# A change to a kernel

A Trainium2 kernel in Tile for eight cores. Each change is traced through the code before it is run; then its result is given, and at the end why.

## The inputs

From the reference program:

~~~python
kernel_name = 'mk_seq_postln_d1_jaxref_r8_15ba76'
_drawn_inputs = setup_float32
def setup_float32(seed: int=0):
    np.random.seed(seed)
    _w = jnp.asarray
    def _L0_attn_setup():
        import jax, jax.numpy as jnp
        import numpy as np
        D_MODEL = 256
        N_HEADS = 16
        SEQ_LEN = 256
        BATCH = 2
        BIAS_MAX = 8.0
        def alibi_bias(n_heads, seq_len, dtype):
            pos = jnp.arange(1 - seq_len, 1, dtype=dtype)
            m = jnp.arange(1, n_heads + 1, dtype=dtype) * (BIAS_MAX / n_heads)
            slopes = 1.0 / 2.0 ** m
            return pos[None, :] * slopes[:, None]
        key = jax.random.key(0)
        k1, k2, k3 = jax.random.split(key, 3)
        s = 1.0 / np.sqrt(D_MODEL)
        x = jax.random.normal(k1, (BATCH, SEQ_LEN, D_MODEL), dtype=jnp.float32)
        Wqkv = jax.random.normal(k2, (3 * D_MODEL, D_MODEL), dtype=jnp.float32) * s
        b_qkv = jnp.zeros((3 * D_MODEL,), dtype=jnp.float32)
        Wout = jax.random.normal(k3, (D_MODEL, D_MODEL), dtype=jnp.float32) * s
        b_out = jnp.zeros((D_MODEL,), dtype=jnp.float32)
        return {'x': x, 'Wqkv': Wqkv, 'b_qkv': b_qkv, 'Wout': Wout, 'b_out': b_out}
    _L0_attn_in = _L0_attn_setup()
    def _L0_ffn_setup():
        import jax, jax.numpy as jnp
        import numpy as np
        TOP_K = 8
        key = jax.random.key(0)
        k0, k1, k2, k3, k4 = jax.random.split(key, 5)
        B, S, H = (1, 128, 256)
        E, I = (64, 96)
        return {'hidden_states': jax.random.normal(k0, (B, S, H), dtype=jnp.float32), 'gate_w': jax.random.normal(k1, (E, H), dtype=jnp.float32) * 0.02, 'w1': jax.random.normal(k2, (E, H, I), dtype=jnp.float32) * 0.02, 'w3': jax.random.normal(k3, (E, H, I), dtype=jnp.float32) * 0.02, 'w2': jax.random.normal(k4, (E, I, H), dtype=jnp.float32) * 0.02}
    _L0_ffn_in = _L0_ffn_setup()
    _d = {'L0_attn_x': _L0_attn_in['x'], 'L0_attn_Wqkv': _L0_attn_in['Wqkv'], 'L0_attn_b_qkv': _L0_attn_in['b_qkv'], 'L0_attn_Wout': _L0_attn_in['Wout'], 'L0_attn_b_out': _L0_attn_in['b_out'], 'L0_ffn_gate_w': _L0_ffn_in['gate_w'], 'L0_ffn_w1': _L0_ffn_in['w1'], 'L0_ffn_w3': _L0_ffn_in['w3'], 'L0_ffn_w2': _L0_ffn_in['w2']}
    _x0 = _d['L0_attn_x']
    _d['L0_attn_x'] = jax.random.normal(jax.random.fold_in(jax.random.key(0), 1), (2, 512, 256), dtype=_x0.dtype)
    del _x0
    return _d
def setup_float32(seed=0):
    import zlib
    import numpy as np
    out = dict(_drawn_inputs(seed))
    spreads = {'L0_attn_b_qkv': (0.0, 0.1), 'L0_attn_b_out': (0.0, 0.1)}
    factors = {'L0_ffn_gate_w': 8.0, 'L0_ffn_w1': 8.0, 'L0_ffn_w3': 8.0, 'L0_ffn_w2': 8.0}
    for name, (base, spread) in spreads.items():
        noise = np.random.default_rng([zlib.crc32(name.encode()), seed]).standard_normal(out[name].shape)
        drawn = base * np.exp(spread * noise) if base else spread * noise
        out[name] = jnp.asarray(drawn.astype(out[name].dtype))
    for name, factor in factors.items():
        out[name] = (out[name] * factor).astype(out[name].dtype)
    return out
def setup_inputs():
    return {k: jnp.asarray(v).astype(jnp.bfloat16) for k, v in setup_float32(0).items()}
~~~

## The kernel

This version passes the check below. Lines that stand in the diff are not repeated here, as marked.

~~~python
# ... lines 1 to 3 stand in the diff
import concourse.bass as bass
AF = mybir.ActivationFunctionType
ALU = mybir.AluOpType
AX = mybir.AxisListType
BF = mybir.dt.bfloat16
F32 = mybir.dt.float32
I32 = mybir.dt.int32
GROUPS = [list(range(8))]
BHEADS = 8
LIM = 67.0
STEP = 8.0
PIECES = [(0, 3), (1, 2)]
BLK = [[(0, 0, 64, 0), (1, 64, 32, 32), (2, 96, 32, 32), (3, 128, 32, 32)], [(0, 0, 64, 0), (1, 64, 64, 0), (2, 128, 32, 32)]]
DIAG = [[0, 128], [64, 128]]
DEN_MIN = float(np.exp(-64.0))
def input_shard_spec():
    r8 = ("core_a", "core_b", "hbm")
    return {
        "L0_attn_x": ("core_a", None, None),
        "L0_ffn_w1": (r8, None, None),
        "L0_ffn_w3": (r8, None, None),
        "L0_ffn_w2": (r8, None, None),
    }
def _consts():
    bf = ml_dtypes.bfloat16
    slopes = 2.0 ** (-0.5 * (np.arange(16) + 1))
    ident = np.eye(128, dtype=np.float32)
    al = np.zeros((128, 512), np.float32)
    k = np.arange(512)
    for rg in range(4):
        for r, row in enumerate([k % 128, k % 128, k - k % 128, k - k % 128, np.ones(512), np.ones(512)]):
            al[32 * rg + r] = row
    vw = np.ones((128, 4, 16), np.float32)
    for h in range(BHEADS, 16):
        for kt in range(4):
            vw[:, kt, h] = np.exp(slopes[h] * (128 * kt + np.arange(128) - 256))
    p = np.arange(128)
    mp = np.stack([0.25 * ((p // 16) % 2 == 0), 0.25 * ((p // 16) % 2 == 1)], axis=1)
# ... lines 42 to 47 stand in the diff
    for j in range(4):
        ar = np.zeros((128, 4, 128), np.float32)
        pos = np.concatenate([128 * t + 32 * j + np.arange(32) for t in PIECES[0] + PIECES[1]])
        for h in range(16):
            m, rg, pr = h // 8, (h % 8) // 2, h % 2
            s = slopes[h]
            shi = float(np.float32(s).astype(bf))
            slo = float(np.float32(s - shi).astype(bf))
            off = -s * (pos if h < BHEADS else np.full(128, 256))
            ohi = off.astype(np.float32).astype(bf).astype(np.float64)
            olo = off - ohi
            for r, v in enumerate([shi, slo, shi, slo, ohi, olo]):
                ar[32 * rg + r, 2 * m + pr, :] = v
        mask = (p[:, None] <= 32 * j + np.arange(32)[None, :]).astype(np.float32)
        neg = np.tile(-30000.0 * (1 - mask.T), (4, 1))
        full = -30000.0 * (k[None, :] > pos[:, None])
        perj[j] = np.concatenate([ar[:, 0:2].reshape(128, 256), neg], axis=1)
        slow[j] = np.concatenate([ar.reshape(128, 512), full], axis=1)
    selx = np.zeros((128, 6, 128), np.float32)
    g = np.arange(768)
    for i in range(4):
        for e in range(8):
            selx[32 * i + e] = (g // 96 == e).reshape(6, 128)
    return first, al.astype(bf), perj.astype(bf), slow.astype(bf), selx.reshape(128, 768).astype(bf)
def kernel(tc, ins, outs):
    nc = tc.nc
    x = ins["L0_attn_x"]
    wqkv = ins["L0_attn_Wqkv"]
    bqkv = ins["L0_attn_b_qkv"]
    wout = ins["L0_attn_Wout"]
    bout = ins["L0_attn_b_out"]
    gw = ins["L0_ffn_gate_w"]
    w1, w3, w2 = ins["L0_ffn_w1"], ins["L0_ffn_w3"], ins["L0_ffn_w2"]
    out = outs[0]
    c_first, c_al, c_perj, c_slow, c_selx = _consts()
    d_first = nc.inline_tensor(c_first, name="c_first")
    d_al = nc.inline_tensor(c_al, name="c_al")
# ... lines 85 to 96 stand in the diff
        thr, stp = cst[:, 138:146], cst[:, 146:154]
        vw = cst[:, 154:218].rearrange("p (t h) -> p t h", t=4)
        al = sb.tile([128, 512], BF, name="al")
        wq = sb.tile([128, 6, 256], BF, name="wq")
        xs = sb.tile([128, 4, 256], BF, name="xs")
        xq = sb.tile([128, 256], BF, name="xq")
        cj = sb.tile([128, 384], BF, name="cj")
        ar = cj[:, 0:256].rearrange("p (a c) -> p a c", a=2)
        neg = cj[:, 256:384]
        brow = sb.tile([4, 128], BF, name="brow")
        bvrow = sb.tile([2, 128], BF, name="bvrow")
        wo = sb.tile([128, 2, 256], BF, name="wo")
        bo = sb.tile([128, 256], BF, name="bo")
        gws = sb.tile([64, 256], BF, name="gws")
        w1s = sb.tile([128, 2, 768], BF, name="w1s")
        w3s = sb.tile([128, 2, 768], BF, name="w3s")
        w2s = sb.tile([128, 6, 256], BF, name="w2s")
        selx = sb.tile([128, 6, 128], BF, name="selx")
        zw = sb.tile([128, 512], BF, name="zw")
        warm = sb.tile([128, 1], F32, name="warm")
        nc.vector.memset(zw[:], 0.0)
        nc.vector.memset(warm[:], 0.0)
        nc.scalar.dma_start(out=cst[:], in_=d_first[:, :])
        nc.sync.dma_start(out=xs[:], in_=x[0, :, :].rearrange("(a p) f -> p a f", p=128))
        nc.scalar.dma_start(out=wq[:, 0:2, :], in_=wqkv[0:256, :].rearrange("(a p) f -> p a f", p=128))
        pid = nc.sync.partition_id()
        j = nc.sync.snap(pid % 4)
        nc.scalar.dma_start(out=wq[:, 2:4, :], in_=wqkv[256:512, :].rearrange("(a p) f -> p a f", p=128))
        for i, t in enumerate(PIECES[0] + PIECES[1]):
            nc.sync.dma_start(out=xq[32 * i:32 * i + 32, :], in_=x[0, bass.ds(j * 32 + 128 * t, 32), :])
        nc.scalar.dma_start(out=brow[:], in_=bqkv[0:512].rearrange("(a p) -> a p", p=128))
        nc.scalar.dma_start(out=wq[:, 4:6, :], in_=wqkv[512:768, :].rearrange("(a p) f -> p a f", p=128))
        nc.scalar.dma_start(out=al[:], in_=d_al[:, :])
        nc.sync.dma_start(out=cj[:], in_=d_perj[bass.ds(j, 1), :, :].rearrange("o p f -> p (o f)"))
        nc.scalar.activation(warm[:], warm[:], AF.Exp)
        nc.sync.dma_start(out=wo[:], in_=wout[:, :].rearrange("(a p) f -> p a f", p=128))
        for pr in range(2):
            nc.sync.dma_start(out=bvrow[pr:pr + 1, :].rearrange("o (h d) -> o h d", h=8),
                              in_=bqkv[512:768].rearrange("(o h r d) -> r o h d", o=1, r=2, d=16)[pr])
        nc.sync.dma_start(out=bo[:], in_=bout[:].rearrange("(o f) -> o f", o=1).broadcast_to([128, 256]))
        nc.sync.dma_start(out=gws[:], in_=gw[:, :])
        for kt in range(2):
            nc.sync.dma_start(out=w1s[:, kt, :].rearrange("p (e i) -> p e i", e=8),
                              in_=w1[:, kt * 128:kt * 128 + 128, :].rearrange("e p i -> p e i"))
            nc.sync.dma_start(out=w3s[:, kt, :].rearrange("p (e i) -> p e i", e=8),
                              in_=w3[:, kt * 128:kt * 128 + 128, :].rearrange("e p i -> p e i"))
        nc.sync.dma_start(out=selx[:], in_=d_selx[:, :].rearrange("p (a f) -> p a f", a=6))
        nc.sync.dma_start(out=w2s[:], in_=w2[:, :, :].rearrange("e i h -> (e i) h").rearrange("(a p) h -> p a h", p=128))
        wT = sb.tile([128, 2, 768], BF, name="wT")
        xT = sb.tile([128, 2, 512], BF, name="xT")
        xqT = sb.tile([128, 2, 128], BF, name="xqT")
        woP = sb.tile([128, 2, 256], BF, name="woP")
        woX = sb.tile([128, 2, 2, 128], BF, name="woX")
        gwT = sb.tile([128, 2, 64], BF, name="gwT")
        bias = sb.tile([128, 4], F32, name="bias")
        bv = sb.tile([128, 2], F32, name="bv")
        mpf = sb.tile([128, 2], F32, name="mpf")
        va = sb.tile([128, 4, 16, 17], BF, name="va")
        ones = sb.tile([128, 128], BF, name="ones")
        lnc = sb.tile([128, 2], F32, name="lnc")
        cwx = [sb.tile([64, 8, 4, 32], BF, name=f"cwx{i}") for i in range(2)]
        nc.gpsimd.memset(ones[:], 1.0)
        nc.gpsimd.memset(lnc[:, 0:1], 1e-5)
        nc.gpsimd.memset(lnc[:, 1:2], -0.5)
        nc.gpsimd.tensor_copy(mpf[:], cst[:, 128:130])
        nc.gpsimd.tensor_copy(va[:, :, :, 16:17], vw.unsqueeze(3))
        for i in range(2):
            nc.gpsimd.memset(cwx[i][:], 0.0)
        wp = small([128, 512], F32, "wp")
# ... lines 166 to 204 stand in the diff
                nc.tensor.matmul(qp[:, m, :], lhsT=wT[:, kt, m * 128:m * 128 + 128], rhs=xqT[:, kt, :], start=kt == 0, stop=kt == 1)
# ... lines 206 to 212 stand in the diff
                nc.tensor.matmul(kp[:, m, :], lhsT=wT[:, kt, 256 + m * 128:256 + m * 128 + 128], rhs=xT[:, kt, :], start=kt == 0, stop=kt == 1)
# ... lines 214 to 228 stand in the diff
        np2 = small([128, 512], F32, "nrm")
# ... lines 230 to 251 stand in the diff
            m, rg, pr = h // 8, (h % 8) // 2, h % 2
            rows, rows6 = slice(32 * rg, 32 * rg + 32), slice(32 * rg, 32 * rg + 6)
            first = h % 2 == 0
            for kt, c0, n, q0 in BLK[pc]:
                q = slice(64 * pc + q0, 64 * pc + q0 + n)
                nc.tensor.matmul(st[:, a, c0:c0 + n], lhsT=kT[rows, m, kt * 128:kt * 128 + 128], rhs=qm[rows, m, pr, q],
                                 start=first, stop=False, skip_group_check=True)
                first = False
                if h < BHEADS:
                    nc.tensor.matmul(st[:, a, c0:c0 + n], lhsT=al[rows6, kt * 128:kt * 128 + 128], rhs=ar[rows6, pr, q],
                                     start=False, stop=False, skip_group_check=True)
            for c0 in DIAG[pc]:
                nc.tensor.matmul(st[:, a, c0:c0 + 32], lhsT=neg[rows, :], rhs=cst[rows, rows], start=False, stop=True, skip_group_check=True)
        def score_step(i):
            pc, i4 = i // 4, i % 4
            st = big([128, 2, 512], F32, "st")
# ... lines 268 to 282 stand in the diff
            nc.vector.bn_stats(s6[:], src)
# ... lines 284 to 328 stand in the diff
            tx2 = small([128, 2, 64], BF, "tx1")
            for m in range(2):
                nc.tensor.transpose(tx2[:, m, :], x1l[:, m * 128:m * 128 + 128], cst[0:64, 0:64])
            nc.vector.tensor_copy(x1lT[:], tx2[:])
            lp = small([64, 64], F32, "lp")
# ... lines 334 to 339 stand in the diff
            e2 = wk.tile([64, 64], F32, name="e2")
            zz = wk.tile([64, 4], F32, name="zz")
            cwf = wk.tile([64, 64], F32, name="cwf")
            nc.vector.max(m8[:], lp[:])
            nc.vector.tensor_scalar(zz[:, 0:1], m8[:, 0:1], -0.5, None, ALU.mult)
            nc.scalar.activation(ee[:], lp[:], AF.Tanh, bias=zz[:, 0:1], scale=0.5)
            nc.vector.match_replace(lr[:], m8[:], lp[:], -3.0e38)
            nc.vector.tensor_scalar(lr[:], lr[:], -2.0e38, None, ALU.is_le)
            nc.vector.tensor_scalar(e2[:], ee[:], -1.0, 1.0, ALU.mult, ALU.add)
            nc.vector.reciprocal(e2[:], e2[:])
            nc.vector.scalar_tensor_tensor(ee[:], ee[:], 1.0, e2[:], ALU.add, ALU.mult, accum_out=zz[:, 1:2])
# ... lines 351 to 411 stand in the diff
            def gu(pc, mt):
                p = big([128, 2, 512], F32, "gu")
                for wi, wsb in enumerate((w1s, w3s)):
                    for kt in range(2):
                        nc.tensor.matmul(p[:, wi, :], lhsT=wsb[:, kt, mt * 128:mt * 128 + 128], rhs=xT_all[pc][:, :, kt, :],
                                         start=kt == 0, stop=kt == 1)
                nc.scalar.activation(gs[pc][:, mt, :], p[:, 0, :], AF.Silu)
                nc.vector.tensor_tensor(gs[pc][:, mt, :], gs[pc][:, mt, :], p[:, 1, :], ALU.mult)
            def cwbc(pc):
                for i in range(3):
                    p = big([128, 2, 512], F32, "cwp")
                    for b in range(2):
                        mt = 2 * i + b
                        rows = slice(32 * (mt % 4), 32 * (mt % 4) + 32)
                        nc.tensor.matmul(p[:, b, :], lhsT=selx[rows, mt, :], rhs=cwR[pc][rows, :, :], start=True, stop=True)
# ... lines 427 to 473 stand in the diff
~~~

## The check

Each version is built for the chip and then run in the instruction-level simulator with its race detector on. The run must end, and the outputs must be finite and agree with the reference within bounds. A version can fail by a data race, a semaphore race, a deadlock, NaN or inf, wrong values, a read of memory that it has not written, or a refusal by the build. The simulator fills memory that was never written with NaN and refuses most reads of bytes that still belong to an earlier tile. Tile gives a tile its slot at its first write; tiles of one tag take their slots in the order in which the code first writes them, while other ready work may be reordered; a deadlock over slots is found when the kernel is built.

## Change 1, to the kernel above

~~~diff
--- before.py
+++ after.py
@@ -1,3 +1,4 @@
+from contextlib import ExitStack
 import numpy as np
 import ml_dtypes
 from concourse import mybir
@@ -42,6 +43,7 @@
     hind = (p[:, None] // 16 == np.arange(8)[None, :]).astype(np.float32)
     thr = np.tile((4 * (LIM + STEP * np.arange(8))) ** 2, (128, 1))
     stp = np.full((128, 8), -STEP)
+    stp[:, 7] = -1e30
     first = np.concatenate([ident, mp, hind, thr, stp, vw.reshape(128, 64)], axis=1).astype(bf)
     perj = np.zeros((4, 128, 384), np.float32)
     slow = np.zeros((4, 128, 1024), np.float32)
@@ -85,12 +87,19 @@
     d_perj = nc.inline_tensor(c_perj, name="c_perj")
     d_slow = nc.inline_tensor(c_slow, name="c_slow")
     d_selx = nc.inline_tensor(c_selx, name="c_selx")
-    with tc.sbuf_pool(name="sb", bufs=1) as sb, tc.sbuf_pool(name="wk", bufs=3) as wk, \
-            tc.psum_pool(name="pb", bufs=3) as pb, tc.psum_pool(name="psm", bufs=2) as psm:
+    ET = mybir.EngineType
+    with tc.manual_schedule(engines={ET.PE, ET.Activation, ET.DVE, ET.Pool}), tc.sbuf_pool(name="sb", bufs=1) as sb, tc.sbuf_pool(name="wk", bufs=3) as wk, \
+            ExitStack() as phase:
+        pools = {}
+        def psum(nb, ns):
+            phase.close()
+            pools["b"] = phase.enter_context(tc.psum_pool(name="pb", bufs=nb))
+            pools["s"] = phase.enter_context(tc.psum_pool(name="psm", bufs=ns))
+        psum(2, 4)
         def big(shape, dt, name):
-            return pb.tile(shape, dt, name=name, tag="big")
+            return pools["b"].tile(shape, dt, name=name, tag="big")
         def small(shape, dt, name):
-            return psm.tile(shape, dt, name=name, tag="small")
+            return pools["s"].tile(shape, dt, name=name, tag="small")
         cst = sb.tile([128, 218], BF, name="cst")
         ident = cst[:, 0:128]
         hind = cst[:, 130:138]
@@ -166,39 +175,40 @@
         for i in range(5):
             nc.tensor.matmul(wp[:], lhsT=zw[:, 0:128], rhs=zw[:], start=True, stop=True)
         def wsec(sec):
-            t = big([128, 2, 1024], BF, "wtp")
+            t = small([128, 2, 256], BF, "wtp")
             for kt in range(2):
                 for a in range(2):
                     nc.tensor.transpose(t[:, kt, a * 128:a * 128 + 128], wq[:, 2 * sec + a, kt * 128:kt * 128 + 128], ident)
             return t
-        tx = big([128, 2, 1024], BF, "xtp")
+        qf = sb.tile([128, 2, 128], BF, name="qf")
+        qm = sb.tile([128, 2, 2, 128], BF, name="qm")
+        qs = sb.tile([128, 2, 128], BF, name="qs")
+        ks = sb.tile([128, 2, 512], BF, name="ks")
+        kT = sb.tile([128, 2, 512], BF, name="kT")
+        nq = sb.tile([128, 1], BF, name="nq")
+        nq1 = sb.tile([1, 1], BF, name="nq1")
+        rq = sb.tile([128, 8], F32, name="rq")
+        nk = sb.tile([128, 1], F32, name="nk")
+        nk2 = sb.tile([128, 1], F32, name="nk2")
+        viol = sb.tile([128, 8], BF, name="viol")
+        okx = sb.tile([128, 8], F32, name="okx")
+        shf = sb.tile([128, 1], F32, name="shf")
+        tx = small([128, 2, 512], BF, "xtp")
         for kt in range(2):
             for a in range(4):
                 nc.tensor.transpose(tx[:, kt, a * 128:a * 128 + 128], xs[:, a, kt * 128:kt * 128 + 128], ident)
-        nc.scalar.activation(xT[:, 0, :], tx[:, 0, 0:512], AF.Copy)
+        nc.scalar.activation(xT[:, 0, :], tx[:, 0, :], AF.Copy)
+        nc.vector.tensor_copy(xT[:, 1, :], tx[:, 1, :])
+        tq = wsec(0)
+        nc.vector.tensor_copy(wT[:, :, 0:256], tq[:])
         ts2 = small([128, 512], BF, "tsm")
-        nc.vector.tensor_copy(xT[:, 1, :], tx[:, 1, 0:512])
-        tq = wsec(0)
-        nc.vector.tensor_copy(wT[:, :, 0:256], tq[:, :, 0:256])
         for kt in range(2):
             nc.tensor.transpose(ts2[:, kt * 128:kt * 128 + 128], xq[:, kt * 128:kt * 128 + 128], ident)
         nc.tensor.transpose(ts2[:, 256:260], brow[:, :], cst[0:4, 0:4])
         nc.scalar.activation(xqT[:], ts2[:, 0:256].rearrange("p (a f) -> p a f", a=2), AF.Copy)
+        tk = wsec(1)
+        nc.vector.tensor_copy(wT[:, :, 256:512], tk[:])
         nc.vector.tensor_copy(bias[:], ts2[:, 256:260])
-        tk = wsec(1)
-        nc.vector.tensor_copy(wT[:, :, 256:512], tk[:, :, 0:256])
-        qf = sb.tile([128, 2, 128], BF, name="qf")
-        qm = sb.tile([128, 2, 2, 128], BF, name="qm")
-        qs = sb.tile([128, 2, 128], BF, name="qs")
-        ks = sb.tile([128, 2, 512], BF, name="ks")
-        nq = sb.tile([128, 1], BF, name="nq")
-        nq1 = sb.tile([1, 1], BF, name="nq1")
-        rq = sb.tile([128, 8], F32, name="rq")
-        nk = sb.tile([128, 1], F32, name="nk")
-        viol = sb.tile([128, 8], BF, name="viol")
-        okx = sb.tile([128, 8], F32, name="okx")
-        ok = sb.tile([128, 1], F32, name="ok")
-        shf = sb.tile([128, 1], F32, name="shf")
         qp = small([128, 2, 128], F32, "qp")
         for m in range(2):
             for kt in range(2):
@@ -206,7 +216,6 @@
         for m in range(2):
             nc.scalar.activation(qs[:, m, :], qp[:, m, :], AF.Square, bias=bias[:, m:m + 1])
         nc.vector.tensor_tensor(qf[:], qp[:], bias[:, 0:2].unsqueeze(2).broadcast_to([128, 2, 128]), ALU.add)
-        kT = sb.tile([128, 2, 512], BF, name="kT")
         kp = big([128, 2, 512], F32, "kp")
         for m in range(2):
             for kt in range(2):
@@ -214,15 +223,17 @@
         np_ = small([128, 512], F32, "nrm")
         for m in range(2):
             nc.tensor.matmul(np_[:, 8 * m:8 * m + 8], lhsT=qs[:, m, :], rhs=hind, start=True, stop=True)
-        nc.vector.tensor_reduce(nq[:], np_[:, 0:16], AX.X, ALU.max)
-        nc.tensor.matmul(np_[0:1, 16:144], lhsT=nq[:], rhs=ident, start=True, stop=True)
         for m in range(2):
             nc.scalar.activation(ks[:, m, :], kp[:, m, :], AF.Square, bias=bias[:, 2 + m:3 + m])
-        nc.vector.tensor_scalar(kT[:, 0, :], kp[:, 0, :], bias[:, 2:3], None, ALU.add)
-        nc.vector.tensor_reduce(nq1[:], np_[0:1, 16:144], AX.X, ALU.max)
-        nc.tensor.matmul(np_[:, 144:145], lhsT=ones[0:1, :], rhs=nq1[:], start=True, stop=True)
         for pr in range(2):
             nc.vector.tensor_scalar(qm[:, :, pr, :], qf[:], mpf[:, pr:pr + 1], None, ALU.mult)
+        nc.vector.tensor_reduce(nq[:], np_[:, 0:16], AX.X, ALU.max)
+        nc.vector.tensor_scalar(kT[:, 0, :], kp[:, 0, :], bias[:, 2:3], None, ALU.add)
+        tv = wsec(2)
+        nc.tensor.matmul(np_[0:1, 16:144], lhsT=nq[:], rhs=ident, start=True, stop=True)
+        nc.vector.tensor_reduce(nq1[:], np_[0:1, 16:144], AX.X, ALU.max)
+        nc.vector.tensor_copy(wT[:, :, 512:768], tv[:])
+        nc.tensor.matmul(np_[:, 144:145], lhsT=ones[0:1, :], rhs=nq1[:], start=True, stop=True)
         nc.vector.tensor_scalar(nk[:], np_[:, 144:145], 1e-20, None, ALU.add)
         nc.vector.reciprocal(nk[:], nk[:])
         nc.vector.tensor_scalar(rq[:], thr, nk[:], None, ALU.mult)
@@ -230,22 +241,18 @@
         for m in range(2):
             for t in range(4):
                 nc.tensor.matmul(np2[:, 32 * m + 8 * t:32 * m + 8 * t + 8], lhsT=ks[:, m, t * 128:t * 128 + 128], rhs=hind, start=True, stop=True)
-        nk2 = sb.tile([128, 1], F32, name="nk2")
         nc.vector.tensor_reduce(nk2[:], np2[:, 0:64], AX.X, ALU.max)
         nc.vector.tensor_scalar(viol[:], rq[:], nk2[:], None, ALU.is_lt)
         nc.tensor.matmul(np2[:, 64:72], lhsT=ones[:], rhs=viol[:], start=True, stop=True)
         nc.vector.scalar_tensor_tensor(okx[:], np2[:, 64:72], 0.5, stp, ALU.is_gt, ALU.mult, accum_out=shf[:])
-        nc.vector.tensor_scalar(ok[:], okx[:, 7:8], -1.0, None, ALU.is_gt)
         nc.vector.tensor_scalar(kT[:, 1, :], kp[:, 1, :], bias[:, 3:4], None, ALU.add)
-        tv = wsec(2)
-        nc.vector.tensor_copy(wT[:, :, 512:768], tv[:, :, 0:256])
         def vproj(t2):
-            vp = big([128, 2, 512], F32, "vp")
+            vp = small([128, 2, 256], F32, "vp")
             for tt in range(2):
                 t = 2 * t2 + tt
                 for kt in range(2):
-                    nc.tensor.matmul(vp[:, tt, 0:256], lhsT=xT[:, kt, t * 128:t * 128 + 128], rhs=wT[:, kt, 512:768], start=kt == 0, stop=kt == 1)
-                nc.vector.tensor_tensor(va[:, t, :, 0:16], vp[:, tt, 0:256].rearrange("p (h d) -> p h d", h=16),
+                    nc.tensor.matmul(vp[:, tt, :], lhsT=xT[:, kt, t * 128:t * 128 + 128], rhs=wT[:, kt, 512:768], start=kt == 0, stop=kt == 1)
+                nc.vector.tensor_tensor(va[:, t, :, 0:16], vp[:, tt, :].rearrange("p (h d) -> p h d", h=16),
                                         vw[:, t, :].unsqueeze(2).broadcast_to([128, 16, 16]), ALU.mult)
         pT = [sb.tile([128, 16, 160], BF, name=f"pT{i}") for i in range(2)]
         def scores(pc, st, a, h):
@@ -268,15 +275,52 @@
             for hh in range(2):
                 for b in range(2):
                     scores(pc, st[:, :, 160 * hh:160 * hh + 160], b, 4 * i4 + 2 * b + hh)
-            nc.scalar.activation(pT[pc][:, 4 * i4:4 * i4 + 4, :].rearrange("p (b h) c -> p b (h c)", b=2), st[:, :, 0:320], AF.Exp,
-                                 scale=ok[:], bias=shf[:])
+            nc.scalar.activation(pT[pc][:, 4 * i4:4 * i4 + 4, :].rearrange("p (b h) c -> p b (h c)", b=2), st[:, :, 0:320], AF.Exp, bias=shf[:])
         def pv_step(cp, pc, i4):
-            for h in range(4 * i4, 4 * i4 + 4):
-                pr = h % 2
-                for kt, c0, n, q0 in BLK[pc]:
-                    nc.tensor.matmul(cp[64 * pr + q0:64 * pr + q0 + n, h // 2, 0:17], lhsT=pT[pc][:, h, c0:c0 + n], rhs=va[:, kt, h, :],
-                                     start=h < 2 and kt == 0, stop=True, skip_group_check=True)
-        def layernorm(src, dst, n):
+            blks = [(kt, c0 + d, q0 + d) for kt, c0, n, q0 in BLK[pc] for d in range(0, n, 32)]
+            for h0 in range(4 * i4, 4 * i4 + 4, 2):
+                for kt, c0, q0 in blks:
+                    for h in (h0, h0 + 1):
+                        p0 = 64 * (h % 2) + q0
+                        nc.tensor.matmul(cp[p0:p0 + 32, h // 2, 0:17], lhsT=pT[pc][:, h, c0:c0 + 32], rhs=va[:, kt, h, :],
+                                         start=h < 2 and kt == 0, stop=True, skip_group_check=True)
+        x1f = [sb.tile([64, 256], F32, name=f"x1f{i}") for i in range(2)]
+        def woprep():
+            nc.gpsimd.tensor_copy(woX[:].rearrange("p a r (h d) -> p a r h d", h=8), wo[:].rearrange("p a (h r d) -> p a r h d", r=2, d=16))
+            tw = small([128, 2, 384], BF, "wtp")
+            for pr in range(2):
+                for a in range(2):
+                    nc.tensor.transpose(tw[:, pr, a * 128:a * 128 + 128], woX[:, a, pr, :], ident)
+                nc.tensor.transpose(tw[:, pr, 256:320], gws[:, pr * 128:pr * 128 + 128], cst[0:64, 0:64])
+            nc.tensor.transpose(tw[:, 0, 320:322], bvrow[:, :], cst[0:2, 0:2])
+            nc.vector.tensor_copy(woP[:], tw[:, :, 0:256])
+            nc.vector.tensor_copy(gwT[:], tw[:, :, 256:320])
+            nc.vector.tensor_copy(bv[:], tw[:, 0, 320:322])
+        def t_ctx(pc, cp):
+            ctx = wk.tile([128, 128], BF, name="ctx")
+            den = wk.tile([128, 8], F32, name="den")
+            rec = wk.tile([128, 8], F32, name="rec")
+            nc.vector.tensor_scalar(den[:], cp[:, :, 16], 1e-30, None, ALU.max)
+            nc.vector.reciprocal(rec[:], den[:])
+            nc.vector.tensor_tensor(ctx[:].rearrange("p (h d) -> p h d", h=8), cp[:, :, 0:16],
+                                    rec[:].unsqueeze(2).broadcast_to([128, 8, 16]), ALU.mult)
+            return ctx, den
+        def t_res(pc):
+            yp = small([64, 256], F32, "yp")
+            idp = cst[:, 64 * pc:64 * pc + 64]
+            nc.tensor.matmul(yp[:], lhsT=idp, rhs=xq[:], start=True, stop=False)
+            nc.tensor.matmul(yp[:], lhsT=idp, rhs=bo[:], start=False, stop=False)
+            return yp
+        def t_ctxT(ctx):
+            ctxT = wk.tile([128, 2, 64], BF, name="ctxT")
+            tc2 = small([128, 128], BF, "tc2")
+            nc.tensor.transpose(tc2[:], ctx[:], ident)
+            nc.vector.tensor_tensor(ctxT[:], tc2[:].rearrange("p (r q) -> p r q", r=2), bv[:].unsqueeze(2).broadcast_to([128, 2, 64]), ALU.add)
+            return ctxT
+        def t_out(yp, ctxT):
+            for pr in range(2):
+                nc.tensor.matmul(yp[:], lhsT=ctxT[:, pr, :], rhs=woP[:, pr, :], start=False, stop=pr == 1)
+        def t_stats(src, n):
             s6 = wk.tile([n, 6], F32, name="s6")
             mv = wk.tile([n, 2], F32, name="mv")
             rs = wk.tile([n, 2], F32, name="rs")
@@ -284,45 +328,19 @@
             nc.vector.bn_aggr(mv[:], s6[:])
             nc.gpsimd.tensor_tensor(rs[:, 1:2], mv[:, 1:2], lnc[0:n, 0:1], ALU.add)
             nc.gpsimd.tensor_tensor(rs[:, 0:1], rs[:, 1:2], lnc[0:n, 1:2], ALU.pow)
-            nc.vector.tensor_scalar(dst, src, mv[:, 0:1], rs[:, 0:1], ALU.subtract, ALU.mult)
             return mv, rs
-        xT_all = [sb.tile([128, 8, 2, 64], BF, name=f"xTa{i}") for i in range(2)]
-        cwR = [sb.tile([128, 8, 64], BF, name=f"cwR{i}") for i in range(2)]
-        cwS = [sb.tile([128, 8, 64], BF, name=f"cwS{i}") for i in range(2)]
-        yR = [sb.tile([128, 8, 128], BF, name=f"yR{i}") for i in range(2)]
-        yS = [sb.tile([128, 8, 128], BF, name=f"yS{i}") for i in range(2)]
-        oR = [sb.tile([64, 8, 256], BF, name=f"oR{i}") for i in range(2)]
-        x1T = [sb.tile([128, 2, 64], BF, name=f"x1T{i}") for i in range(2)]
-        x1 = [sb.tile([64, 256], BF, name=f"x1{i}") for i in range(2)]
-        shared = [t[:] for l in (xT_all, cwR, yR, oR) for t in l]
-        yps = {}
-        def tail1(pc, cp):
-            ctx = wk.tile([128, 128], BF, name="ctx")
-            rec = wk.tile([128, 8], F32, name="rec")
-            nc.vector.reciprocal(rec[:], cp[:, :, 16])
-            nc.vector.tensor_tensor(ctx[:].rearrange("p (h d) -> p h d", h=8), cp[:, :, 0:16],
-                                    rec[:].unsqueeze(2).broadcast_to([128, 8, 16]), ALU.mult)
-            ctxT = wk.tile([128, 2, 64], BF, name="ctxT")
-            yp = big([64, 256], F32, "yp")
-            idp = cst[:, 64 * pc:64 * pc + 64]
-            nc.tensor.matmul(yp[:], lhsT=idp, rhs=xq[:], start=True, stop=False)
-            nc.tensor.matmul(yp[:], lhsT=idp, rhs=bo[:], start=False, stop=False)
-            tc2 = small([128, 128], BF, "tc2")
-            nc.tensor.transpose(tc2[:], ctx[:], ident)
-            nc.vector.tensor_tensor(ctxT[:], tc2[:].rearrange("p (r q) -> p r q", r=2), bv[:].unsqueeze(2).broadcast_to([128, 2, 64]), ALU.add)
-            for pr in range(2):
-                nc.tensor.matmul(yp[:], lhsT=ctxT[:, pr, :], rhs=woP[:, pr, :], start=False, stop=pr == 1)
-            return yp
-        def tail2(pc, yp):
-            mv, rs = layernorm(yp[:], x1[pc][:], 64)
+        def t_norm(dst, src, st):
+            nc.vector.tensor_scalar(dst, src, st[0][:, 0:1], st[1][:, 0:1], ALU.subtract, ALU.mult)
+        def t_x1T(pc):
             tx1 = small([128, 2, 64], BF, "tx1")
             for m in range(2):
                 nc.tensor.transpose(tx1[:, m, :], x1[pc][:, m * 128:m * 128 + 128], cst[0:64, 0:64])
             nc.vector.tensor_copy(x1T[pc][:], tx1[:])
+        def t_x1f(pc, yp, st):
             nm = wk.tile([64, 1], F32, name="nm")
-            nc.vector.scalar_tensor_tensor(nm[:], mv[:, 0:1], -1.0, rs[:, 0:1], ALU.mult, ALU.mult)
-            nc.scalar.activation(x1f[pc][:], yp[:], AF.Identity, bias=nm[:], scale=rs[:, 0:1])
-        def router(pc):
+            nc.vector.scalar_tensor_tensor(nm[:], st[0][:, 0:1], -1.0, st[1][:, 0:1], ALU.mult, ALU.mult)
+            nc.scalar.activation(x1f[pc][:], yp[:], AF.Identity, bias=nm[:], scale=st[1][:, 0:1])
+        def r_logits(pc):
             x1l = wk.tile([64, 256], BF, name="x1l")
             x1lT = wk.tile([128, 2, 64], BF, name="x1lT")
             nc.gpsimd.tensor_tensor(x1l[:], x1f[pc][:], x1[pc][:], ALU.subtract)
@@ -334,6 +352,8 @@
             for i, l in enumerate((x1T[pc], x1lT)):
                 for m in range(2):
                     nc.tensor.matmul(lp[:], lhsT=l[:, m, :], rhs=gwT[:, m, :], start=i + m == 0, stop=i + m == 2)
+            return lp
+        def r_top(pc, lp):
             m8 = wk.tile([64, 8], F32, name="m8")
             lr = wk.tile([64, 64], F32, name="lr")
             ee = wk.tile([64, 64], F32, name="ee")
@@ -351,61 +371,76 @@
             nc.vector.scalar_tensor_tensor(cwf[:], lr[:], 1.0, ee[:], ALU.mult, ALU.mult, accum_out=zz[:, 2:3])
             nc.vector.scalar_tensor_tensor(zz[:, 3:4], zz[:, 1:2], 1e-20, zz[:, 2:3], ALU.mult, ALU.add)
             nc.vector.reciprocal(zz[:, 3:4], zz[:, 3:4])
-            nc.vector.tensor_scalar(cwx[pc][:, :, 0, 0:8], cwf[:].rearrange("p (s e) -> p s e", s=8), zz[:, 3:4], None, ALU.mult)
-            for rep in range(1, 4):
-                nc.gpsimd.tensor_copy(cwx[pc][:, :, rep, 0:8], cwx[pc][:, :, 0, 0:8])
+            nc.vector.tensor_scalar(cwx[pc][:, :, :, 0:8], cwf[:].rearrange("p (s e) -> p s e", s=8).unsqueeze(2).broadcast_to([64, 8, 4, 8]),
+                                    zz[:, 3:4], None, ALU.mult)
+        def r_cw(pc):
             tcw = small([128, 8, 64], BF, "tcw")
             for s in range(8):
                 nc.tensor.transpose(tcw[:, s, :], cwx[pc][:, s, :, :].rearrange("p r e -> p (r e)"), cst[0:64, 0:64])
             nc.vector.tensor_copy(cwS[pc][:], tcw[:])
-        x1f = [sb.tile([64, 256], F32, name=f"x1f{i}") for i in range(2)]
-        for i in range(3):
-            score_step(i)
-            if i < 2:
-                vproj(i)
-        nc.gpsimd.tensor_copy(woX[:].rearrange("p a r (h d) -> p a r h d", h=8), wo[:].rearrange("p a (h r d) -> p a r h d", r=2, d=16))
-        tw = big([128, 2, 1024], BF, "wtp")
-        for pr in range(2):
-            for a in range(2):
-                nc.tensor.transpose(tw[:, pr, a * 128:a * 128 + 128], woX[:, a, pr, :], ident)
-            nc.tensor.transpose(tw[:, pr, 256:320], gws[:, pr * 128:pr * 128 + 128], cst[0:64, 0:64])
-        nc.tensor.transpose(tw[:, 0, 320:322], bvrow[:, :], cst[0:2, 0:2])
-        nc.vector.tensor_copy(woP[:], tw[:, :, 0:256])
-        nc.vector.tensor_copy(gwT[:], tw[:, :, 256:320])
-        nc.vector.tensor_copy(bv[:], tw[:, 0, 320:322])
+        xT_all = [sb.tile([128, 8, 2, 64], BF, name=f"xTa{i}") for i in range(2)]
+        cwR = [sb.tile([128, 8, 64], BF, name=f"cwR{i}") for i in range(2)]
+        cwS = [sb.tile([128, 8, 64], BF, name=f"cwS{i}") for i in range(2)]
+        yR = [[sb.tile([128, 8, 64], BF, name=f"yR{i}{k}") for k in range(2)] for i in range(2)]
+        yS = [[sb.tile([128, 8, 64], BF, name=f"yS{i}{k}") for k in range(2)] for i in range(2)]
+        oR = [sb.tile([64, 8, 256], BF, name=f"oR{i}") for i in range(2)]
+        x1T = [sb.tile([128, 2, 64], BF, name=f"x1T{i}") for i in range(2)]
+        x1 = [sb.tile([64, 256], BF, name=f"x1{i}") for i in range(2)]
+        shared = [t[:] for l in (xT_all, cwR, yR[0], yR[1], oR) for t in l]
+        score_step(0)
+        score_step(1)
+        vproj(0)
+        score_step(2)
+        vproj(1)
+        woprep()
+        score_step(3)
         cp = [small([128, 8, 32], F32, "cp") for i in range(2)]
         pv_step(cp[0], 0, 0)
-        score_step(3)
+        score_step(4)
         pv_step(cp[0], 0, 1)
-        score_step(4)
+        score_step(5)
         pv_step(cp[0], 0, 2)
-        score_step(5)
+        score_step(6)
         pv_step(cp[0], 0, 3)
-        score_step(6)
+        ctx0, den0 = t_ctx(0, cp[0])
         score_step(7)
         nc.scalar.activation(warm[:], warm[:], AF.Silu)
-        yp0 = tail1(0, cp[0])
-        tail2(0, yp0)
-        with tc.collective(replica_groups=GROUPS, shared_outs=shared, sems=9) as cc:
+        ctxT0 = t_ctxT(ctx0)
+        yp0 = t_res(0)
+        pv_step(cp[1], 1, 0)
+        t_out(yp0, ctxT0)
+        st0 = t_stats(yp0[:], 64)
+        pv_step(cp[1], 1, 1)
+        pv_step(cp[1], 1, 2)
+        t_norm(x1[0][:], yp0[:], st0)
+        t_x1T(0)
+        pv_step(cp[1], 1, 3)
+        with tc.collective(replica_groups=GROUPS, shared_outs=shared, sems=10) as cc:
             def xcast(pc):
                 cc.remote_dma_broadcast_einops(xT_all[pc][:].rearrange("p r a f -> p r (a f)"), x1T[pc][:].rearrange("p a f -> p (a f)"),
                                                remote_sem=cc.sems[pc], repeat="R p f -> S p R f")
             def cwcast(pc):
                 cc.remote_dma_broadcast_einops(cwR[pc][:], cwS[pc][:], remote_sem=cc.sems[2 + pc], rearrange="R p S f -> S p R f")
             xcast(0)
-            for i in range(4):
-                pv_step(cp[1], 1, i)
-            yp1 = tail1(1, cp[1])
-            tail2(1, yp1)
+            t_x1f(0, yp0, st0)
+            ctx1, den1 = t_ctx(1, cp[1])
+            ctxT1 = t_ctxT(ctx1)
+            yp1 = t_res(1)
+            t_out(yp1, ctxT1)
+            st1 = t_stats(yp1[:], 64)
+            lp0 = r_logits(0)
+            t_norm(x1[1][:], yp1[:], st1)
+            t_x1T(1)
             xcast(1)
-            router(0)
+            t_x1f(1, yp1, st1)
+            r_top(0, lp0)
+            psum(3, 2)
+            r_cw(0)
             cwcast(0)
-            router(1)
+            lp1 = r_logits(1)
+            r_top(1, lp1)
+            r_cw(1)
             cwcast(1)
-            cc.wait_inc(cc.sems[0], 16, acquire=[xT_all[0][:]])
-            cc.wait_inc(cc.sems[1], 16, acquire=[xT_all[1][:]])
-            cc.wait_inc(cc.sems[2], 16, acquire=[cwR[0][:]])
-            cc.wait_inc(cc.sems[3], 16, acquire=[cwR[1][:]])
             asb = [sb.tile([128, 6, 512], BF, name=f"asb{i}") for i in range(2)]
             cwB = [sb.tile([128, 6, 512], BF, name=f"cwB{i}") for i in range(2)]
             gs = [sb.tile([128, 6, 512], BF, name=f"gs{i}") for i in range(2)]
@@ -427,47 +462,57 @@
                     nc.scalar.activation(cwB[pc][:, 2 * i:2 * i + 2, :], p[:], AF.Copy)
             def acw(pc, mt):
                 nc.vector.tensor_tensor(asb[pc][:, mt, :], gs[pc][:, mt, :], cwB[pc][:, mt, :], ALU.mult)
-            def yout(pc):
-                for ht in range(2):
-                    p = small([128, 512], F32, "yps")
-                    for mt in range(6):
-                        nc.tensor.matmul(p[:], lhsT=w2s[:, mt, ht * 128:ht * 128 + 128], rhs=asb[pc][:, mt, :], start=mt == 0, stop=mt == 5)
-                    if ht == 0:
-                        nc.vector.tensor_copy(yS[pc][:, :, 64 * ht:64 * ht + 64], p[:].rearrange("p (r f) -> p r f", r=8))
-                    else:
-                        nc.scalar.activation(yS[pc][:, :, 64 * ht:64 * ht + 64], p[:].rearrange("p (r f) -> p r f", r=8), AF.Copy)
-                cc.remote_dma_broadcast_einops(yR[pc][:], yS[pc][:], remote_sem=cc.sems[4 + pc], rearrange="R p S f -> S p R f")
-                cc.wait_inc(cc.sems[4 + pc], 16, acquire=[yR[pc][:]])
+            def yout(pc, ht):
+                p = small([128, 512], F32, "yps")
+                for mt in range(6):
+                    nc.tensor.matmul(p[:], lhsT=w2s[:, mt, ht * 128:ht * 128 + 128], rhs=asb[pc][:, mt, :], start=mt == 0, stop=mt == 5)
+                pv = p[:].rearrange("p (r f) -> p r f", r=8)
+                nc.vector.tensor_copy(yS[pc][ht][:, 0:4, :], pv[:, 0:4, :])
+                nc.scalar.activation(yS[pc][ht][:, 4:8, :], pv[:, 4:8, :], AF.Copy)
+                cc.remote_dma_broadcast_einops(yR[pc][ht][:], yS[pc][ht][:], remote_sem=cc.sems[4 + 2 * pc + ht], rearrange="R p S f -> S p R f")
             def final(pc):
                 zp = small([64, 256], F32, "zp")
                 nc.tensor.matmul(zp[:], lhsT=cst[0:64, 0:64], rhs=x1[pc][:], start=True, stop=True)
                 for ht in range(2):
+                    cc.wait_inc(cc.sems[4 + 2 * pc + ht], 16, acquire=[yR[pc][ht][:]])
                     for r in range(8):
-                        nc.tensor.matmul(zp[:, 128 * ht:128 * ht + 128], lhsT=yR[pc][:, r, 64 * ht:64 * ht + 64], rhs=ident,
+                        nc.tensor.matmul(zp[:, 128 * ht:128 * ht + 128], lhsT=yR[pc][ht][:, r, :], rhs=ident,
                                          start=False, stop=True, skip_group_check=True)
                 ob = wk.tile([64, 256], BF, name="ob")
-                layernorm(zp[:], ob[:], 64)
-                cc.remote_dma_broadcast_einops(oR[pc][:], ob[:], remote_sem=cc.sems[6 + pc], repeat="R p f -> S p R f")
-                cc.wait_inc(cc.sems[6 + pc], 16, acquire=[oR[pc][:]])
+                st = t_stats(zp[:], 64)
+                t_norm(ob[:], zp[:], st)
+                cc.remote_dma_broadcast_einops(oR[pc][:], ob[:], remote_sem=cc.sems[8 + pc], repeat="R p f -> S p R f")
+            def store(pc):
+                cc.wait_inc(cc.sems[8 + pc], 16, acquire=[oR[pc][:]])
                 for i in range(2):
                     t = PIECES[pc][i]
                     for b in range(2):
                         eng = nc.sync if b == 0 else nc.scalar
                         eng.dma_start(out=out[b, 128 * t:128 * t + 128, :].rearrange("(j q) d -> q j d", j=4),
                                       in_=oR[pc][32 * i:32 * i + 32, 4 * b:4 * b + 4, :])
+            cc.wait_inc(cc.sems[0], 16, acquire=[xT_all[0][:]])
             for mt in range(6):
                 gu(0, mt)
+            cc.wait_inc(cc.sems[1], 16, acquire=[xT_all[1][:]])
+            cc.wait_inc(cc.sems[2], 16, acquire=[cwR[0][:]])
+            gu(1, 0)
             cwbc(0)
             for mt in range(6):
                 acw(0, mt)
-            for mt in range(2):
-                gu(1, mt)
-            yout(0)
-            for mt in range(2, 6):
-                gu(1, mt)
+            gu(1, 1)
+            gu(1, 2)
+            yout(0, 0)
+            yout(0, 1)
+            gu(1, 3)
+            gu(1, 4)
+            gu(1, 5)
+            cc.wait_inc(cc.sems[3], 16, acquire=[cwR[1][:]])
             cwbc(1)
+            final(0)
             for mt in range(6):
                 acw(1, mt)
-            final(0)
-            yout(1)
+            yout(1, 0)
+            yout(1, 1)
+            store(0)
             final(1)
+            store(1)
~~~

### Trace

1. The hunks, in order.
 - Import of `ExitStack`.
 - `stp[:, 7] = -1e30`, a constant in `cst`.
 - A manual schedule for PE, Activation, DVE and Pool. PSUM pools are made by `psum(2, 4)` and later `psum(3, 2)`.
 - `wsec`, `tx`, `vp`, `tw` and `yp` move from tag "big" to "small". `ok` is removed, and the norm chain and `tv` are reordered.
 - `pv_step` is cut into 32-row blocks.
 - `layernorm`, `tail1`, `tail2` and `router` are split into `t_*` and `r_*`. `den` is clamped, and `cwx` is written in one instruction.
 - `yR` and `yS` become four tiles each, with 10 semaphores and later waits.

2. Bank counts. "big" `[128, 2, 512]` F32 is 4 KiB, two banks. `psum(2, 4)` takes 4 + 4 = 8 banks and `psum(3, 2)` takes 6 + 2 = 8. The new small tiles: `tx` 2 × 512 × 2 = 2048 bytes, `wsec` 1024, `vp` 2 × 256 × 4 = 2048, `tw` 2 × 384 × 2 = 1536, `yp` 1024. Each fits one bank.

3. Can the four small slots jam under a fixed order? Suppose they rotate by first write: `wp` s0, `tx` s1, `tq` s2, `ts2` s3, `tk` s0, `qp` s1, `np_` s2, `tv` s3. For `tv`, the last read of `ts2` is `tensor_copy(bias[:], ts2[:, 256:260])`, well before it. Then `np2` s0, `vp` s1 and s2, `tw` s3. `np_` is last read at `nk`, before the second `vp`.
 Next, by first write and not by the `tile()` call: `cp[0]` s0, `tc2` s1, `yp0` s2, `cp[1]` s3, `tx1` s0. `cp[0]` is finished by `t_ctx(0, cp[0])`. Then, in the same supposed rotation, `tc2` s1, `yp1` s2 (after `t_x1f(0, yp0, st0)`), `tx2` s3 (after `t_ctx(1, cp[1])`), `lp0` s0, `tx1` s1. Every release stands earlier in the code than the write that needs it.

4. Big, first phase: `kp` and the `st` tiles. `kp` is last read by the `kT[:, 1, :]` line, before `score_step(0)`. Each `st` ends at its own Exp. Two slots suffice.

5. Does `phase.close()` cut off a live tile? The call stands after `r_top(0, lp0)`, the last reader of `lp0`, and after `t_x1f(1, yp1, st1)`, the last reader of `yp1`. No name from the old pools is used afterwards. `ExitStack` may be filled again after `close()`, and the PSUM pools lie innermost, so `wk` and `sb` stay open. Ordering between old and new tenants of a bank is Tile's slot bookkeeping.
 In the second phase small goes `tcw` s0, `tx2` s1, `lp1` s0, `tcw` s1, `yps` s0, s1, `zp` s0, `yps` s1, s0, `zp` s1. `zp` of `final(0)` ends at `t_norm`, before `yout(1, 1)` needs s0.

6. Shared banks. `tx` is now read by ACT (`tx[:, 0, :]`) and DVE (`tx[:, 1, :]`) in one bank. `vp` has PE writing `tt` = 1 while DVE reads `tt` = 0, and `yps` is halved between DVE and ACT. The Trainium skill's PSUM page says any two engines on one bank and quadrant collide, even two reads. All three pairs are within one tile, and Tile serializes same-bank pairs of two engines within a tensor, so they are ordered. The second `start` in `vp` clears written-bits only; group 0 is complete and its data stays.

7. `pv_step` by hand, `pc` = 0: `blks` = (0,0,0), (0,32,32), (1,64,32), (2,96,32), (3,128,32). Pair (0, 1): kt 0 writes p0 = 0, 64, then 32, 96, each with `start`. Each quadrant is therefore cleared once, before any accumulate. kt 1 to 3 add at 32 and 96. For h = 2, columns 32 to 48 have clear bits, so the first write overwrites and later ones add. For `pc` = 1 the list is (0,0,0), (0,32,32), (1,64,0), (1,96,32), (2,128,32): tile 1 queries get kt 0 and 1, tile 2 queries kt 0 to 2. The last `c0` + 32 = 160 fits `pT`. All matmuls use K = 128, so no two row tiles meet; column tiles of one bank on different partitions are permitted.

8. `yp0` is opened by `t_res(0)`, and `pv_step(cp[1], 1, 0)` runs before `t_out`. Could its `start` clear `yp0`'s bits? `cp[1]` is another live tile, hence another bank. Closed.

9. Numbers. `okx` is 0 or 1 times `stp`. With no violation, 0 × -1e30 is zero and `shf` = 0. Head norms of q and k are near 4 to 7, so the product over 4 is far below 67, and no column fires; the removed `ok` was then 1. -1e30 is finite in bf16. The clamp at 1e-30 leaves positive denominators as they are.

10. Operands. `cwx[pc][:, :, :, 0:8]` is `[64, 8, 4, 8]` and its input is broadcast to the same shape: three free dims, SBUF on both sides. The columns from 8 up come from the Pool `memset`. The GpSimd operands, among them `mv`, `rs`, `lnc`, `x1l`, `x1f` and `x1`, are all in SBUF. `lp` is accumulated with `start` at i + m = 0 and `stop` at 2.

11. Engine order. PE issues `tv` transposes before `np_[0:1, 16:144]`; DVE has `nq`, `kT`, `nq1`, the `wT` copy, `nk`. No cycle arises. In `r_logits(0)` Pool has finished `st1`'s two operations before `x1l`, which waits for ACT's `x1f[0]`, issued earlier. `pv_step(cp[0], 0, 0)` follows both `vproj` calls, so all four `va` tiles are written.

12. Semaphores. Indices are 0, 1; 2, 3; 4 + 2·pc + ht = 4 to 7; 8, 9: ten for `sems=10`, one stream each. `shared` lists 2 + 2 + 2 + 2 + 2 tiles.
 Order: casts 0 to 3 sent; wait 0, 1, 2; send 4, 5; wait 3, 4, 5; send 8; send 6, 7; wait 8, 6, 7; send 9; wait 9. Every send precedes its wait on every core, so no core waits on a message queued behind that wait.

13. Do readers come after their waits? `gu(0, …)` follows sem 0, `gu(1, 0)` sem 1, `cwbc(0)` sem 2, `cwbc(1)` sem 3. `yR` is read after the `wait_inc` inside `final`, and `oR` after that in `store`. The `acquire` lists name the same tiles.

14. Names: `ok`, `layernorm`, `tail1`, `tail2` and `router` have no remaining caller. `wk` tags with 3 buffers: the fourth `rs` (in `final(1)`) takes the first's slot, long after `t_x1f(0, …)` read it.

15. Weighing. No printed line shows a fault. The riskiest new access is the reuse of banks across `psum(3, 2)` under a fixed order, closed by `r_top(0, lp0)` and `t_x1f(1, yp1, st1)` standing before it. The manual schedule's own rules are not printed, which leaves some doubt. The forecast is a pass.

Verdict before the run: it passes the check (chance of passing: 77 in 100).

### Result

The version passed the check.

## Why change 1 passed

A near version deadlocked:

~~~text
concourse.bass_interp.DeadlockException: Deadlock detected!
Tile tx1_734 (needed by I-735, InstMatmult from kernel.py::330) is waiting for a slot of tag 'small' of pool 'psm' (bufs=2); all of that tag's slots are held by cp_457, yp_661.
If the tiles on a line above must be live at the same time, raise bufs= for their tag or give some of them another tag.
Core 0, ins I-736, InstMatmult from kernel.py::330 deadlocked waiting for instruction I-735, InstMatmult from kernel.py::330 to start in instruction I-736
Core 0, ins I-737, InstTensorCopy from kernel.py::331 deadlocked waiting for instruction I-735, InstMatmult from kernel.py::330 to complete in instruction I-737
[cut]
~~~

From that version to this one (the hunks that bear on the fault; 7 others are left out):

~~~diff
--- before.py
+++ after.py
@@ -89,9 +90,15 @@
     ET = mybir.EngineType
     with tc.manual_schedule(engines={ET.PE, ET.Activation, ET.DVE, ET.Pool}), tc.sbuf_pool(name="sb", bufs=1) as sb, tc.sbuf_pool(name="wk", bufs=3) as wk, \
-            tc.psum_pool(name="pb", bufs=3) as pb, tc.psum_pool(name="psm", bufs=2) as psm:
+            ExitStack() as phase:
+        pools = {}
+        def psum(nb, ns):
+            phase.close()
+            pools["b"] = phase.enter_context(tc.psum_pool(name="pb", bufs=nb))
+            pools["s"] = phase.enter_context(tc.psum_pool(name="psm", bufs=ns))
+        psum(2, 4)
         def big(shape, dt, name):
-            return pb.tile(shape, dt, name=name, tag="big")
+            return pools["b"].tile(shape, dt, name=name, tag="big")
         def small(shape, dt, name):
-            return psm.tile(shape, dt, name=name, tag="small")
+            return pools["s"].tile(shape, dt, name=name, tag="small")
         cst = sb.tile([128, 218], BF, name="cst")
         ident = cst[:, 0:128]
@@ -428,4 +435,5 @@
             t_x1f(1, yp1, st1)
             r_top(0, lp0)
+            psum(3, 2)
             r_cw(0)
             cwcast(0)
~~~

The place most easily broken is `t_x1T(0)`. Its `tx1` is first written while `cp[1]` is part-filled (`pv_step(cp[1], 1, 3)` is still to come) and `yp0` still awaits `t_x1f(0, yp0, st0)`.

The near version had "small" at `bufs=2`. Its message says `tx1_734` waits while `cp_457` and `yp_661` hold all slots; the first is `cp[1]` and the second `yp0`. `cp[0]` is last read in `t_ctx(0, cp[0])`, and in this version's order 203 tiles and instructions are made between `cp[1]` and `yp0`, as many as lie between the numbers 457 and 661. Under the manual schedule neither can be freed. The last `pv_step` stands behind the `tx1` transposes on PE. The `nm` instruction, which `t_x1f` needs, stands on DVE behind `tensor_copy(x1T[pc][:], tx1[:])`. The message shows the start of that chain, I-736 and I-737 (the copy) behind I-735; the rest is read from the order of the code.

`psum(2, 4)` gives "small" four slots, so beside `cp[1]` and `yp0` two are left, and `tx1` takes one whose tile is finished (`cp[0]` in the rotation of step 3). The rule, a slot at first write and a build failure when none can be freed, comes from the section "The check" and the message. `psum(3, 2)` stands only after `t_x1f(1, yp1, st1)` and `r_top(0, lp0)`.

The kernel before change 1 also had two small slots, but there `yp` was "big", `tail2(0, yp0)` preceded every `pv_step(cp[1], …)`, and the order was not manual.

The trace in hindsight. The forecast was right. Step 3 decided it: it rotated the four small slots by first write and had `tx1` follow the finished `cp[0]` beside live `yp0` and `cp[1]`. Recounted, its releases all stand earlier than the writes that need them. Step 15 ranked the `psum(3, 2)` switch as riskiest; the near run shows that the `tx1` slot is the one that jams when "small" has two.

Step 9 is false in "leaves positive denominators as they are": `ALU.max` with 1e-30 raises a positive value below 1e-30. Its norms of 4 to 7 were an estimate.

The pass settles, for the simulator, step 15's doubt about the manual schedule and step 5's reuse of banks after `phase.close()`. The chip was not run.

To carry over. When a fixed engine order interleaves a long accumulation with another tile's tail, count the tiles of each tag live at every first write, and check that each release does not stand behind that write on an engine's queue.
